# A change to a kernel

A Trainium2 kernel in Tile. Each change is traced through the code before it is run; then its result is given, and at the end why.

## The kernel

This version passes the check below.

~~~python
from contextlib import ExitStack
import concourse.bass as bass
import concourse.tile as tile
from concourse import mybir
from concourse.masks import make_identity
from concourse._compat import with_exitstack
FP = mybir.dt.float32
AF = mybir.ActivationFunctionType
ALU = mybir.AluOpType
AX = mybir.AxisListType
P = 128
N = 64
D = 512
K = D // P
H = 8
TT = 2
T = TT * P
EPS = 1e-5
@with_exitstack
def kernel_body(ctx: ExitStack, tc: tile.TileContext, a: dict, out: bass.AP):
    nc = tc.nc
    x_d, adj_d, adjT_d = a["x"], a["adj"], a["adjT"]
    n_tok = x_d.shape[0]
    n_blk = n_tok // T
    const = ctx.enter_context(tc.tile_pool(name="const", bufs=1))
    wpool = ctx.enter_context(tc.tile_pool(name="weights", bufs=1))
    big = ctx.enter_context(tc.tile_pool(name="big", bufs=2))
    med = ctx.enter_context(tc.tile_pool(name="med", bufs=3))
    small = ctx.enter_context(tc.tile_pool(name="small", bufs=4))
    ps_tr = ctx.enter_context(tc.tile_pool(name="ps_tr", bufs=2, space=bass.MemoryType.PSUM))
    ps_mm = ctx.enter_context(tc.tile_pool(name="ps_mm", bufs=3, space=bass.MemoryType.PSUM))
    ps_sc = ctx.enter_context(tc.tile_pool(name="ps_sc", bufs=2, space=bass.MemoryType.PSUM))
    ps_sm = ctx.enter_context(tc.tile_pool(name="ps_sm", bufs=1, space=bass.MemoryType.PSUM))
    def load(b: int):
        x = big.tile([P, TT, D], FP, tag="x", name=f"x_{b}", bufs=3)
        nc.sync.dma_start(x, x_d[b * T : (b + 1) * T, :].rearrange("(t p) d -> p t d", p=P))
        adj = med.tile([P, TT, N], FP, tag="adj", name=f"adj_{b}")
        nc.sync.dma_start(adj, adj_d[b * T : (b + 1) * T, :].rearrange("(t p) j -> p t j", p=P))
        adjT = med.tile([P, TT, N], FP, tag="adjT", name=f"adjT_{b}")
        nc.sync.dma_start(adjT, adjT_d[b * T : (b + 1) * T, :].rearrange("(t p) j -> p t j", p=P))
        return x, adj, adjT
    first = load(0)
    def weight(name: str, cols: int, engine):
        w = wpool.tile([P, K, cols], FP, tag=name, name=name)
        engine.dma_start(w, a[name].rearrange("(k p) o -> p k o", p=P))
        return w
    def column(name: str):
        c = const.tile([P, K], FP, tag=name, name=name)
        nc.scalar.dma_start(c, a[name])
        return c
    def row(name: str):
        r = const.tile([P, D], FP, tag=name, name=name)
        nc.scalar.dma_start(r, a[name].to_broadcast([P, D]))
        return r
    places = {"q": "L3_Wk2", "k": "L2_Wo", "qT": "L3_Wk0", "kT": "L3_Wk1"}
    def factor(ap, which: str, layer: int):
        w = wpool.tile([P, K, D], FP, tag=places[which], name=f"{which}_{layer}")
        nc.scalar.dma_start(w, ap.rearrange("(k p) o -> p k o", p=P))
        return w
    f0 = [factor(a["L0_Wqk"][:, i * D : (i + 1) * D], c, 0) for i, c in enumerate("qk")]
    w0v = weight("L0_Wv", D, nc.scalar)
    mcol = const.tile([P, n_tok // P], FP, tag="mcol", name="mcol")
    nc.scalar.dma_start(mcol, a["maskcol"])
    b1q, b1k, b1v = column("L1_bq"), column("L1_bk"), row("L1_bv")
    w1v = weight("L1_Wv", D, nc.scalar)
    b2q, b2k, b2v, b2o = column("L2_bq"), column("L2_bk"), row("L2_bv"), row("L2_bo")
    w2q, w2k, w2v = (weight(f"L2_W{c}", D, nc.scalar) for c in "qkv")
    ident = const.tile([P, P], FP, tag="ident", name="ident")
    make_identity(nc, ident)
    ones_bd = const.tile([P, P], FP, tag="ones_bd", name="ones_bd")
    nc.gpsimd.memset(ones_bd, 0.0)
    eye = const.tile([P, N], FP, tag="eye", name="eye")
    for g in range(2):
        h = slice(g * N, (g + 1) * N)
        nc.vector.memset(ones_bd[h, h], 1.0)
        nc.vector.tensor_copy(eye[h, :], ident[h, h])
    neghalf = const.tile([P, TT], FP, tag="neghalf", name="neghalf")
    nc.gpsimd.memset(neghalf, -0.5)
    msc = const.tile([P, n_tok // P], FP, tag="msc", name="msc")
    nc.vector.tensor_scalar(msc, mcol, float(D) ** -0.5, None, ALU.mult)
    n_bd = 4
    bds = []
    for i in range(n_bd):
        e = const.tile([P, TT, P], FP, tag=f"bd{i}", name=f"bd{i}")
        nc.gpsimd.memset(e, 0.0)
        bds.append(e)
    pbds = []
    for i in range(2):
        e = const.tile([P, TT, H // 2, P], FP, tag=f"pbd{i}", name=f"pbd{i}")
        nc.gpsimd.memset(e, 0.0)
        pbds.append(e)
    turn = [0]
    def next_bd():
        turn[0] += 1
        return bds[turn[0] % n_bd]
    def norm_T(x, name: str):
        stats = small.tile([P, TT, 6], FP, tag="stats", name=f"stats_{name}")
        mv = small.tile([P, TT, 2], FP, tag="mv", name=f"mv_{name}")
        for t in range(TT):
            nc.vector.bn_stats(stats[:, t, :], x[:, t, :])
            nc.vector.bn_aggr(mv[:, t, :], stats[:, t, :])
        ve = small.tile([P, TT], FP, tag="ve", name=f"ve_{name}")
        nc.vector.tensor_scalar(ve, mv[:, :, 1], EPS, None, ALU.add)
        rstd = small.tile([P, TT], FP, tag="rstd", name=f"rstd_{name}")
        nc.gpsimd.tensor_tensor(rstd, ve, neghalf, ALU.pow)
        nmr = small.tile([P, TT], FP, tag="nmr", name=f"nmr_{name}")
        nc.vector.scalar_tensor_tensor(nmr, mv[:, :, 0], -1.0, rstd, ALU.mult, ALU.mult)
        hT = big.tile([P, K, T], FP, tag="hT", name=f"hT_{name}")
        hs = []
        for t in range(TT):
            h = med.tile([P, D], FP, tag="h", name=f"h_{name}_{t}", bufs=6)
            hs.append(h)
            nc.scalar.activation(
                h, x[:, t, :], AF.Relu, bias=nmr[:, t : t + 1], scale=rstd[:, t : t + 1]
            )
            pt = ps_tr.tile([P, K, P], FP, tag="tr", name=f"tr_{name}_{t}")
            for k in range(K):
                nc.tensor.transpose(pt[:, k, :], h[:, k * P : (k + 1) * P], ident)
            nc.vector.tensor_copy(hT[:, :, t * P : (t + 1) * P], pt)
        return hs, hT
    def project_T(hT, w, col0: int, bias, tag: str, name: str):
        y = big.tile([P, K, T], FP, tag=tag, name=f"{tag}_{name}")
        per = D // T
        for m0 in range(0, K, per):
            pm = ps_mm.tile([P, per, T], FP, tag="mm", name=f"pm_{tag}_{name}_{m0}")
            for i in range(per):
                c = col0 + (m0 + i) * P
                for k in range(K):
                    nc.tensor.matmul(
                        pm[:, i, :], w[:, k, c : c + P], hT[:, k, :],
                        start=(k == 0), stop=(k == K - 1),
                    )
            ys = y[:, m0 : m0 + per, :]
            if bias is None:
                nc.scalar.copy(ys, pm)
            else:
                for i in range(per):
                    nc.scalar.activation(
                        ys[:, i, :], pm[:, i, :], AF.Identity,
                        bias=bias[:, m0 + i : m0 + i + 1],
                    )
        return y
    def project(hT, w, t: int, name: str, stop: bool = True):
        pm = ps_mm.tile([P, D], FP, tag="mm", name=f"pm_{name}_{t}")
        for k in range(K):
            nc.tensor.matmul(
                pm, hT[:, k, t * P : (t + 1) * P], w[:, k, :],
                start=(k == 0), stop=stop and k == K - 1,
            )
        return pm
    def products(uT, vT, name: str):
        ps = ps_sc.tile([P, TT, N], FP, tag="sc", name=f"sc_{name}")
        for t in range(TT):
            for g in range(2):
                c = slice(t * P + g * N, t * P + (g + 1) * N)
                for k in range(K):
                    nc.tensor.matmul(
                        ps[g * N : (g + 1) * N, t, :], uT[:, k, c], vT[:, k, c],
                        start=(k == 0), stop=(k == K - 1),
                    )
        return ps
    def graph_sums(e, cols: int, name: str):
        ps = ps_sm.tile([P, cols], FP, tag="sm", name=f"sm_{name}")
        nc.tensor.matmul(ps, ones_bd, e, start=True, stop=True)
        return ps
    def normalised_bd(e, eps: float, name: str):
        den = graph_sums(e.rearrange("p t i -> p (t i)"), TT * N, name)
        r = small.tile([P, TT, N], FP, tag="r", name=f"r_{name}", bufs=2)
        rf = r.rearrange("p t i -> p (t i)")
        if eps:
            nc.vector.tensor_scalar(rf, den, eps, None, ALU.add)
            nc.vector.reciprocal(rf, rf)
        else:
            nc.vector.reciprocal(rf, den)
        bd = next_bd()
        for g in range(2):
            h = slice(g * N, (g + 1) * N)
            nc.vector.tensor_tensor(bd[h, :, h], e[h], r[h], ALU.mult)
        return bd
    def transposed(w, which: str, layer: int):
        wT = wpool.tile([P, K, D], FP, tag=places[f"{which}T"], name=f"{which}T_{layer}")
        for m in range(K):
            pt = ps_tr.tile([P, K, P], FP, tag="tr", name=f"tw_{which}{layer}_{m}")
            for k in range(K):
                nc.tensor.transpose(pt[:, k, :], w[:, k, m * P : (m + 1) * P], ident)
            nc.vector.tensor_copy(wT[:, m, :], pt.rearrange("p k i -> p (k i)"))
        return wT
    def folded(aT, bT, layer: int):
        m = wpool.tile([P, K, D], FP, tag=f"fold{layer}", name=f"fold{layer}")
        for i in range(K):
            pm = ps_mm.tile([P, D], FP, tag="mm", name=f"pf_{layer}_{i}")
            for k in range(K):
                nc.tensor.matmul(
                    pm, aT[:, k, i * P : (i + 1) * P], bT[:, k, :],
                    start=(k == 0), stop=(k == K - 1),
                )
            nc.scalar.copy(m[:, i, :], pm)
        return m
    made0, made1 = [], []
    def setup0():
        qT, kT = (transposed(w, c, 0) for w, c in zip(f0, "qk"))
        return (folded(qT, kT, 0),)
    def setup1():
        qT, kT = (transposed(factor(a[f"L1_W{c}"], c, 1), c, 1) for c in "qk")
        m = folded(kT, qT, 1)
        pu = ps_sm.tile([P, K], FP, tag="sm", name="pu1")
        for i in range(K):
            for k in range(K):
                nc.tensor.matmul(
                    pu[:, i : i + 1], qT[:, k, i * P : (i + 1) * P], b1k[:, k : k + 1],
                    start=(k == 0), stop=(k == K - 1),
                )
        u = const.tile([P, K], FP, tag="u1", name="u1")
        nc.vector.tensor_copy(u, pu)
        bqr = med.tile([P, K, P], FP, tag="pT", name="bqr", bufs=2)
        nc.vector.tensor_copy(bqr, b1q.unsqueeze(2).to_broadcast([P, K, P]))
        pc = ps_mm.tile([P, D], FP, tag="mm", name="pc1")
        for k in range(K):
            nc.tensor.matmul(pc, bqr[:, k, :], kT[:, k, :], start=(k == 0), stop=(k == K - 1))
        c = const.tile([P, D], FP, tag="c1", name="c1")
        nc.scalar.copy(c, pc)
        pd = ps_sm.tile([P, 1], FP, tag="sm", name="pd1")
        for k in range(K):
            nc.tensor.matmul(
                pd, bqr[:, k, :], b1k[:, k : k + 1], start=(k == 0), stop=(k == K - 1)
            )
        d = const.tile([P, 1], FP, tag="d1", name="d1")
        nc.vector.tensor_copy(d, pd)
        return m, u, c, d, weight("L2_Wo", D, nc.scalar), [
            weight(f"L3_Wk{i}", D, nc.scalar) for i in range(3)
        ]
    def layer0(b: int, x, adjT):
        hs, hT = norm_T(x, f"0_{b}")
        if not made0:
            made0.extend(setup0())
        (m0,) = made0
        bd = next_bd()
        for g in range(2):
            h = slice(g * N, (g + 1) * N)
            nc.gpsimd.tensor_tensor(
                bd[h, :, h],
                adjT[h],
                mcol[h, b * TT : (b + 1) * TT].unsqueeze(2).to_broadcast([N, TT, N]),
                ALU.mult,
            )
        w = small.tile([P, TT], FP, tag="w", name=f"w_{b}")
        for t in range(TT):
            pa = ps_mm.tile([P, D], FP, tag="mm", name=f"pa_{b}_{t}")
            nc.tensor.matmul(pa, bd[:, t, :], hs[t], start=True, stop=True)
            agg = med.tile([P, D], FP, tag="agg", name=f"agg_{b}_{t}", bufs=2)
            nc.scalar.copy(agg, pa)
            pg = project(hT, m0, t, f"g0_{b}")
            nc.vector.scalar_tensor_tensor(
                agg, pg, msc[:, b * TT + t : b * TT + t + 1], agg, ALU.mult, ALU.mult,
                accum_out=w[:, t : t + 1],
            )
        wd = small.tile([P, TT, N], FP, tag="e", name=f"wd_{b}")
        nc.vector.tensor_tensor(
            wd,
            eye.unsqueeze(1).to_broadcast([P, TT, N]),
            w.unsqueeze(2).to_broadcast([P, TT, N]),
            ALU.mult,
        )
        wrow = graph_sums(wd.rearrange("p t i -> p (t i)"), TT * N, f"w_{b}")
        mx = small.tile([P, TT], FP, tag="mx0", name=f"mx0_{b}")
        nc.vector.tensor_reduce(
            mx, wrow.rearrange("p (t i) -> p t i", t=TT), AX.X, ALU.max
        )
        nc.vector.tensor_tensor(w, w, mx, ALU.subtract)
        ex = small.tile([P, TT], FP, tag="ex", name=f"ex_{b}")
        nc.scalar.activation(ex, w, AF.Exp)
        tot = graph_sums(ex, TT, f"t_{b}")
        att = small.tile([P, TT], FP, tag="att", name=f"att_{b}")
        nc.vector.reciprocal(att, tot)
        nc.vector.tensor_tensor(att, att, ex, ALU.mult)
        for t in range(TT):
            pv = project(hT, w0v, t, f"v0_{b}")
            nc.vector.scalar_tensor_tensor(
                x[:, t, :], pv, att[:, t : t + 1], x[:, t, :], ALU.mult, ALU.add
            )
    def values(hT, w, bias, name: str):
        v = big.tile([P, TT, D], FP, tag="v", name=f"v_{name}")
        for t in range(TT):
            pv = project(hT, w, t, f"v_{name}")
            nc.vector.tensor_tensor(v[:, t, :], pv, bias, ALU.add)
        return v
    def layer1(b: int, x, adjT):
        hs, hT = norm_T(x, f"1_{b}")
        if not made1:
            made1.extend(setup1())
        m1, u1, c1, d1 = made1[:4]
        gT = project_T(hT, m1, 0, u1, "qT", f"1_{b}")
        be = small.tile([P, TT], FP, tag="be", name=f"be_{b}")
        for t in range(TT):
            hc = med.tile([P, D], FP, tag="agg", name=f"hc_{b}_{t}", bufs=2)
            nc.vector.scalar_tensor_tensor(
                hc, hs[t], 1.0, c1, ALU.mult, ALU.mult, accum_out=be[:, t : t + 1]
            )
        nc.vector.tensor_scalar(be, be, d1, None, ALU.add)
        s = products(gT, hT, f"1_{b}")
        v = values(hT, w1v, b1v, f"1_{b}")
        e = small.tile([P, TT, N], FP, tag="e", name=f"e1_{b}")
        for t in range(TT):
            nc.scalar.activation(e[:, t, :], s[:, t, :], AF.Exp, bias=be[:, t : t + 1])
        nc.vector.tensor_tensor(e, e, adjT, ALU.mult)
        bd = normalised_bd(e, 0.0, f"1_{b}")
        for t in range(TT):
            po = ps_mm.tile([P, D], FP, tag="mm", name=f"po1_{b}_{t}")
            nc.tensor.matmul(po, bd[:, t, :], v[:, t, :], start=True, stop=True)
            nc.vector.tensor_tensor(x[:, t, :], po, x[:, t, :], ALU.add)
    def layer2(b: int, x, adj):
        hq = H // 2
        _, hT = norm_T(x, f"2_{b}")
        qT = project_T(hT, w2q, 0, b2q, "qT", f"2_{b}")
        kT = project_T(hT, w2k, 0, b2k, "kT", f"2_{b}")
        ss = [
            ps_sc.tile([P, TT, hq, N], FP, tag="sc", name=f"s2_{b}_{par}") for par in range(2)
        ]
        for t in range(TT):
            for c in range(hq):
                for g in range(2):
                    tok = slice(t * P + g * N, t * P + (g + 1) * N)
                    for par in range(2):
                        f = slice(par * N, (par + 1) * N)
                        nc.tensor.matmul(
                            ss[par][g * N : (g + 1) * N, t, c, :],
                            qT[f, c, tok], kT[f, c, tok],
                            start=True, stop=True,
                        )
        v = values(hT, w2v, b2v, f"2_{b}")
        for t in range(TT):
            nc.gpsimd.tensor_tensor(x[:, t, :], x[:, t, :], b2o, ALU.add)
        for par in range(2):
            e = med.tile([P, TT, hq, N], FP, tag="e2", name=f"e2_{b}_{par}", bufs=2)
            nc.vector.tensor_tensor(
                e, ss[par], adj.unsqueeze(2).to_broadcast([P, TT, hq, N]), ALU.mult
            )
            mx = small.tile([P, TT, hq], FP, tag="mx2", name=f"mx2_{b}_{par}")
            nc.vector.tensor_reduce(mx, e, AX.X, ALU.max)
            nc.vector.tensor_tensor(
                e, e, mx.unsqueeze(3).to_broadcast([P, TT, hq, N]), ALU.subtract
            )
            nc.scalar.activation(e, e, AF.Exp, scale=0.25)
            r = small.tile([P, TT, hq], FP, tag="r2", name=f"r2_{b}_{par}")
            nc.vector.tensor_reduce(r, e, AX.X, ALU.add)
            nc.vector.reciprocal(r, r)
            for g in range(2):
                h = slice(g * N, (g + 1) * N)
                nc.gpsimd.tensor_tensor(
                    pbds[par][h, :, :, h],
                    e[h],
                    r[h].unsqueeze(3).to_broadcast([N, TT, hq, N]),
                    ALU.mult,
                )
        w2o = made1[4]
        cT = big.tile([P, K, T], FP, tag="hT", name=f"cT_{b}")
        for t in range(TT):
            pc = ps_mm.tile([P, hq, P], FP, tag="mm", name=f"pc_{b}_{t}")
            for par in range(2):
                pt = ps_tr.tile([P, hq, P], FP, tag="tr", name=f"tr2_{b}_{t}_{par}")
                for c in range(hq):
                    nc.tensor.transpose(pt[:, c, :], pbds[par][:, t, c, :], ident)
                pT = med.tile([P, hq, P], FP, tag="pT", name=f"pT_{b}_{t}_{par}", bufs=2)
                nc.scalar.copy(pT, pt)
                for c in range(hq):
                    f = (2 * c + par) * N
                    nc.tensor.matmul(
                        pc[par * N : (par + 1) * N, c, :],
                        v[:, t, f : f + N], pT[:, c, :],
                        start=True, stop=True,
                    )
            nc.scalar.copy(cT[:, :, t * P : (t + 1) * P], pc)
        for t in range(TT):
            po = project(cT, w2o, t, f"o2_{b}")
            nc.vector.tensor_tensor(x[:, t, :], po, x[:, t, :], ALU.add)
    def setup3():
        aw = const.tile([P, K, 2], FP, tag="aw", name="aw")
        nc.sync.dma_start(aw, a["L3_aw"])
        bv = const.tile([P, K], FP, tag="bv3", name="bv3")
        nc.sync.dma_start(bv, a["L3_bv"])
        ab = const.tile([P, 1], FP, tag="ab", name="ab")
        nc.sync.dma_start(ab, a["L3_ab"].to_broadcast([P, 1]))
        halves = []
        for i in range(2):
            w = big.tile([P, K // 2, D], FP, tag="v", name=f"w3vT_{i}")
            nc.sync.dma_start(
                w,
                a["L3_WvT"][i * D // 2 : (i + 1) * D // 2, :].rearrange("(k p) o -> p k o", p=P),
            )
            halves.append(w)
        pu = ps_sm.tile([P, K, 2], FP, tag="sm", name="pu")
        for m in range(K):
            for k in range(K):
                nc.tensor.matmul(
                    pu[:, m, :],
                    halves[k // 2][:, k % 2, m * P : (m + 1) * P],
                    aw[:, k, :],
                    start=(k == 0), stop=(k == K - 1),
                )
        u = const.tile([P, K, 2], FP, tag="u", name="u")
        nc.vector.tensor_copy(u, pu)
        ui = const.tile([P, K, P], FP, tag="ui", name="ui")
        nc.vector.tensor_copy(ui, u[:, :, 1:2].to_broadcast([P, K, P]))
        bvr = med.tile([P, K, P], FP, tag="pT", name="bvr", bufs=2)
        nc.vector.tensor_copy(bvr, bv.unsqueeze(2).to_broadcast([P, K, P]))
        pc = ps_sm.tile([P, 2], FP, tag="sm", name="pc3")
        for k in range(K):
            nc.tensor.matmul(pc, bvr[:, k, :], aw[:, k, :], start=(k == 0), stop=(k == K - 1))
        cc = small.tile([P, 2], FP, tag="cc", name="cc", bufs=1)
        nc.vector.tensor_copy(cc, pc)
        c3 = const.tile([P, 1], FP, tag="c3", name="c3")
        nc.vector.tensor_tensor(c3, cc[:, 0:1], cc[:, 1:2], ALU.add)
        nc.vector.tensor_tensor(c3, c3, ab, ALU.add)
        bs = const.tile([P, D], FP, tag="bs", name="bs")
        nc.sync.dma_start(bs, a["L3_bk"][0:1, :].to_broadcast([P, D]))
        for i in range(1, 3):
            bi = med.tile([P, D], FP, tag="agg", name=f"bk{i}", bufs=2)
            nc.sync.dma_start(bi, a["L3_bk"][i : i + 1, :].to_broadcast([P, D]))
            nc.gpsimd.tensor_tensor(bs, bs, bi, ALU.add)
        return u, ui, c3, bs
    made3 = []
    def layer3(b: int, x, adjT):
        _, hT = norm_T(x, f"3_{b}")
        if not made3:
            made3.extend(setup3())
        u, ui, c3, bs = made3
        w3 = made1[5]
        pj = ps_sm.tile([P, TT], FP, tag="sm", name=f"pj_{b}")
        for t in range(TT):
            for k in range(K):
                nc.tensor.matmul(
                    pj[:, t : t + 1], hT[:, k, t * P : (t + 1) * P], u[:, k, 0:1],
                    start=(k == 0), stop=(k == K - 1),
                )
        sj = small.tile([P, TT], FP, tag="sj", name=f"sj_{b}")
        nc.vector.tensor_scalar(sj, pj, c3, None, ALU.add)
        pi = ps_sc.tile([P, TT, P], FP, tag="sc", name=f"pi_{b}")
        for k in range(K):
            nc.tensor.matmul(
                pi.rearrange("p t i -> p (t i)"), ui[:, k, :], hT[:, k, :],
                start=(k == 0), stop=(k == K - 1),
            )
        z = small.tile([P, TT, N], FP, tag="e", name=f"z_{b}")
        for g in range(2):
            h = slice(g * N, (g + 1) * N)
            nc.vector.tensor_tensor(
                z[h], pi[h, :, h], sj[h].unsqueeze(2).to_broadcast([N, TT, N]), ALU.add
            )
        e = small.tile([P, TT, N], FP, tag="e", name=f"e3_{b}")
        nc.vector.scalar_tensor_tensor(e, z, 0.2, z, ALU.mult, ALU.max)
        nc.scalar.activation(e, e, AF.Exp)
        nc.vector.tensor_tensor(e, e, adjT, ALU.mult)
        bd = normalised_bd(e, 1e-12, f"3_{b}")
        y = [None] * TT
        for i in (2, 1, 0):
            for t in range(TT):
                pm = project(hT, w3[i], t, f"y{i}_{b}", stop=(i == 2))
                if i < 2:
                    nc.tensor.matmul(pm, bd[:, t, :], y[t], start=False, stop=True)
                y[t] = med.tile([P, D], FP, tag="y", name=f"y{i}_{b}_{t}", bufs=4)
                if i:
                    nc.scalar.copy(y[t], pm)
                else:
                    nc.vector.tensor_tensor(y[t], pm, bs, ALU.add)
        for t in range(TT):
            nc.vector.scalar_tensor_tensor(
                x[:, t, :], y[t], 0.0, x[:, t, :], ALU.max, ALU.add
            )
        nc.sync.dma_start(out[b * T : (b + 1) * T, :].rearrange("(t p) d -> p t d", p=P), x)
    for b0 in range(0, n_blk, 2):
        pair = [(b, first if b == 0 else load(b)) for b in (b0, b0 + 1)]
        for b, (x, adj, adjT) in pair:
            layer0(b, x, adjT)
        for b, (x, adj, adjT) in pair:
            layer1(b, x, adjT)
        for b, (x, adj, adjT) in pair:
            layer2(b, x, adj)
        for b, (x, adj, adjT) in pair:
            layer3(b, x, adjT)
def _laid_out(i):
    def column(b):
        return b.reshape(K, P).T
    x = i["x"]
    g, n, d = x.shape
    return {
        "x": x.reshape(g * n, d),
        "adj": i["adj"].reshape(g * n, n),
        "adjT": i["adj"].transpose(0, 2, 1).reshape(g * n, n),
        "nodemask": i["nodemask"],
        "maskcol": i["nodemask"].reshape(g * n // P, P).T,
        "L0_Wqk": i["L0_gnn_Wqk"],
        "L0_Wv": i["L0_gnn_Wv"],
        "L1_Wq": i["L1_gnn_Wq_w"].T,
        "L1_Wk": i["L1_gnn_Wk_w"].T,
        "L1_Wv": i["L1_gnn_Wv_w"].T,
        "L1_bq": column(i["L1_gnn_Wq_b"]),
        "L1_bk": column(i["L1_gnn_Wk_b"]),
        "L1_bv": i["L1_gnn_Wv_b"].reshape(1, D),
        "L2_Wq": i["L2_gnn_Wq"].T,
        "L2_Wk": i["L2_gnn_Wk"].T,
        "L2_Wv": i["L2_gnn_Wv"].T,
        "L2_Wo": i["L2_gnn_Wo"].T,
        "L2_bq": column(i["L2_gnn_bq"]),
        "L2_bk": column(i["L2_gnn_bk"]),
        "L2_bv": i["L2_gnn_bv"].reshape(1, D),
        "L2_bo": i["L2_gnn_bo"].reshape(1, D),
        "L3_WvT": i["L3_gnn_Wv"].T,
        "L3_bv": column(i["L3_gnn_bv"]),
        "L3_aw": i["L3_gnn_aw"].reshape(2, K, P).transpose(2, 1, 0),
        "L3_ab": i["L3_gnn_ab"].reshape(1, 1),
        "L3_Wk0": i["L3_gnn_Wk"][0],
        "L3_Wk1": i["L3_gnn_Wk"][1],
        "L3_Wk2": i["L3_gnn_Wk"][2],
        "L3_bk": i["L3_gnn_bk"],
    }
def kernel(**inputs):
    import numpy as _np
    import concourse.bacc as _bacc
    import concourse.tile as _tile
    from concourse import mybir as _mybir
    from concourse.bass_utils import run_bass_kernel_spmd as _run
    nc = _bacc.Bacc("TRN2", target_bir_lowering=False, num_devices=1)
    arrays, args = {}, {}
    for name, v in _laid_out({k: _np.asarray(v) for k, v in inputs.items()}).items():
        v = _np.ascontiguousarray(v)
        arrays[f"in_{name}_dram"] = v
        args[name] = nc.dram_tensor(
            f"in_{name}_dram", v.shape, _mybir.dt.from_np(v.dtype), kind="ExternalInput"
        ).ap()
    shape = inputs["x"].shape
    out = nc.dram_tensor("out_0_dram", (shape[0] * shape[1], shape[2]), FP, kind="ExternalOutput").ap()
    with _tile.TileContext(nc) as tc:
        kernel_body(tc, args, out)
    r = _run(nc, [arrays], core_ids=[0])
    return r.results[0]["out_0_dram"].reshape(shape)
~~~

## The check

Each version is built for the chip and then run in the instruction-level simulator with its race detector on. The run must end, and the outputs must be finite and agree with the reference within bounds. A version can fail by a data race, a semaphore race, a deadlock, NaN or inf, wrong values, a read of memory that it has not written, or a refusal by the build. The simulator fills memory that was never written with NaN and refuses most reads of bytes that still belong to an earlier tile. Tile gives a tile its slot at its first write; tiles of one tag take their slots in the order in which the code first writes them, while other ready work may be reordered; a deadlock over slots is found when the kernel is built.

## Change 1, to the kernel above

~~~diff
--- before.py
+++ after.py
@@ -34,11 +34,13 @@
     def load(b: int):
         x = big.tile([P, TT, D], FP, tag="x", name=f"x_{b}", bufs=3)
         nc.sync.dma_start(x, x_d[b * T : (b + 1) * T, :].rearrange("(t p) d -> p t d", p=P))
-        adj = med.tile([P, TT, N], FP, tag="adj", name=f"adj_{b}")
-        nc.sync.dma_start(adj, adj_d[b * T : (b + 1) * T, :].rearrange("(t p) j -> p t j", p=P))
+        adjq = med.tile([P, TT, 2, N], FP, tag="adjq", name=f"adjq_{b}")
+        aq = adj_d[b * T : (b + 1) * T, :].rearrange("(t g q) j -> q t g j", g=2, q=N)
+        for g in range(2):
+            nc.sync.dma_start(adjq[g * N : (g + 1) * N], aq)
         adjT = med.tile([P, TT, N], FP, tag="adjT", name=f"adjT_{b}")
         nc.sync.dma_start(adjT, adjT_d[b * T : (b + 1) * T, :].rearrange("(t p) j -> p t j", p=P))
-        return x, adj, adjT
+        return x, adjq, adjT
     first = load(0)
     def weight(name: str, cols: int, engine):
         w = wpool.tile([P, K, cols], FP, tag=name, name=name)
@@ -84,11 +86,6 @@
         e = const.tile([P, TT, P], FP, tag=f"bd{i}", name=f"bd{i}")
         nc.gpsimd.memset(e, 0.0)
         bds.append(e)
-    pbds = []
-    for i in range(2):
-        e = const.tile([P, TT, H // 2, P], FP, tag=f"pbd{i}", name=f"pbd{i}")
-        nc.gpsimd.memset(e, 0.0)
-        pbds.append(e)
     turn = [0]
     def next_bd():
         turn[0] += 1
@@ -308,14 +305,12 @@
             po = ps_mm.tile([P, D], FP, tag="mm", name=f"po1_{b}_{t}")
             nc.tensor.matmul(po, bd[:, t, :], v[:, t, :], start=True, stop=True)
             nc.vector.tensor_tensor(x[:, t, :], po, x[:, t, :], ALU.add)
-    def layer2(b: int, x, adj):
+    def layer2(b: int, x, adjq):
         hq = H // 2
         _, hT = norm_T(x, f"2_{b}")
         qT = project_T(hT, w2q, 0, b2q, "qT", f"2_{b}")
         kT = project_T(hT, w2k, 0, b2k, "kT", f"2_{b}")
-        ss = [
-            ps_sc.tile([P, TT, hq, N], FP, tag="sc", name=f"s2_{b}_{par}") for par in range(2)
-        ]
+        ss = [ps_sc.tile([P, hq, 2, N], FP, tag="sc", name=f"s2_{b}_{t}") for t in range(TT)]
         for t in range(TT):
             for c in range(hq):
                 for g in range(2):
@@ -323,53 +318,56 @@
                     for par in range(2):
                         f = slice(par * N, (par + 1) * N)
                         nc.tensor.matmul(
-                            ss[par][g * N : (g + 1) * N, t, c, :],
-                            qT[f, c, tok], kT[f, c, tok],
+                            ss[t][f, c, g, :], qT[f, c, tok], kT[f, c, tok],
                             start=True, stop=True,
                         )
         v = values(hT, w2v, b2v, f"2_{b}")
         for t in range(TT):
             nc.gpsimd.tensor_tensor(x[:, t, :], x[:, t, :], b2o, ALU.add)
-        for par in range(2):
-            e = med.tile([P, TT, hq, N], FP, tag="e2", name=f"e2_{b}_{par}", bufs=2)
+        pTs = []
+        for t in range(TT):
+            e = med.tile([P, hq, 2, N], FP, tag="e2", name=f"e2_{b}_{t}", bufs=4)
             nc.vector.tensor_tensor(
-                e, ss[par], adj.unsqueeze(2).to_broadcast([P, TT, hq, N]), ALU.mult
-            )
-            mx = small.tile([P, TT, hq], FP, tag="mx2", name=f"mx2_{b}_{par}")
+                e, ss[t], adjq[:, t].unsqueeze(1).to_broadcast([P, hq, 2, N]), ALU.mult
+            )
+            mx = small.tile([P, hq, 2], FP, tag="mx2", name=f"mx2_{b}_{t}")
             nc.vector.tensor_reduce(mx, e, AX.X, ALU.max)
             nc.vector.tensor_tensor(
-                e, e, mx.unsqueeze(3).to_broadcast([P, TT, hq, N]), ALU.subtract
+                e, e, mx.unsqueeze(3).to_broadcast([P, hq, 2, N]), ALU.subtract
             )
             nc.scalar.activation(e, e, AF.Exp, scale=0.25)
-            r = small.tile([P, TT, hq], FP, tag="r2", name=f"r2_{b}_{par}")
+            r = small.tile([P, hq, 2], FP, tag="r2", name=f"r2_{b}_{t}")
             nc.vector.tensor_reduce(r, e, AX.X, ALU.add)
             nc.vector.reciprocal(r, r)
-            for g in range(2):
-                h = slice(g * N, (g + 1) * N)
-                nc.gpsimd.tensor_tensor(
-                    pbds[par][h, :, :, h],
-                    e[h],
-                    r[h].unsqueeze(3).to_broadcast([N, TT, hq, N]),
-                    ALU.mult,
+            p = med.tile([P, hq, 2, N], FP, tag="e2", name=f"p2_{b}_{t}", bufs=4)
+            nc.gpsimd.tensor_tensor(
+                p, e, r.unsqueeze(3).to_broadcast([P, hq, 2, N]), ALU.mult
+            )
+            pt = ps_tr.tile([P, hq, P], FP, tag="tr", name=f"tr2_{b}_{t}")
+            for c in range(hq):
+                nc.tensor.transpose(
+                    pt[:, c, :], p[:, c].rearrange("p g j -> p (g j)"), ident
                 )
+            pT = med.tile([P, hq, P], FP, tag="pT", name=f"pT_{b}_{t}", bufs=2)
+            nc.scalar.copy(pT, pt)
+            pTs.append(pT)
+        pcs = [ps_mm.tile([P, hq, TT, N], FP, tag="mm", name=f"pc_{b}_{g}") for g in range(2)]
+        for t in range(TT):
+            for c in range(hq):
+                for par in range(2):
+                    f = (2 * c + par) * N
+                    for g in range(2):
+                        h = slice(g * N, (g + 1) * N)
+                        nc.tensor.matmul(
+                            pcs[g][par * N : (par + 1) * N, c, t, :],
+                            v[h, t, f : f + N], pTs[t][h, c, par * N : (par + 1) * N],
+                            start=True, stop=True,
+                        )
+        cT = big.tile([P, K, T], FP, tag="hT", name=f"cT_{b}")
+        cg = cT.rearrange("p c (t g q) -> p c t g q", t=TT, g=2)
+        for g in range(2):
+            nc.scalar.copy(cg[:, :, :, g, :], pcs[g])
         w2o = made1[4]
-        cT = big.tile([P, K, T], FP, tag="hT", name=f"cT_{b}")
-        for t in range(TT):
-            pc = ps_mm.tile([P, hq, P], FP, tag="mm", name=f"pc_{b}_{t}")
-            for par in range(2):
-                pt = ps_tr.tile([P, hq, P], FP, tag="tr", name=f"tr2_{b}_{t}_{par}")
-                for c in range(hq):
-                    nc.tensor.transpose(pt[:, c, :], pbds[par][:, t, c, :], ident)
-                pT = med.tile([P, hq, P], FP, tag="pT", name=f"pT_{b}_{t}_{par}", bufs=2)
-                nc.scalar.copy(pT, pt)
-                for c in range(hq):
-                    f = (2 * c + par) * N
-                    nc.tensor.matmul(
-                        pc[par * N : (par + 1) * N, c, :],
-                        v[:, t, f : f + N], pT[:, c, :],
-                        start=True, stop=True,
-                    )
-            nc.scalar.copy(cT[:, :, t * P : (t + 1) * P], pc)
         for t in range(TT):
             po = project(cT, w2o, t, f"o2_{b}")
             nc.vector.tensor_tensor(x[:, t, :], po, x[:, t, :], ALU.add)
@@ -388,19 +386,19 @@
                 a["L3_WvT"][i * D // 2 : (i + 1) * D // 2, :].rearrange("(k p) o -> p k o", p=P),
             )
             halves.append(w)
-        pu = ps_sm.tile([P, K, 2], FP, tag="sm", name="pu")
-        for m in range(K):
+        us = []
+        for s in range(2):
+            awr = med.tile([P, K, P], FP, tag="pT", name=f"awr{s}", bufs=2)
+            nc.vector.tensor_copy(awr, aw[:, :, s : s + 1].to_broadcast([P, K, P]))
+            pu = ps_mm.tile([P, D], FP, tag="mm", name=f"pu{s}")
             for k in range(K):
                 nc.tensor.matmul(
-                    pu[:, m, :],
-                    halves[k // 2][:, k % 2, m * P : (m + 1) * P],
-                    aw[:, k, :],
+                    pu, awr[:, k, :], halves[k // 2][:, k % 2, :],
                     start=(k == 0), stop=(k == K - 1),
                 )
-        u = const.tile([P, K, 2], FP, tag="u", name="u")
-        nc.vector.tensor_copy(u, pu)
-        ui = const.tile([P, K, P], FP, tag="ui", name="ui")
-        nc.vector.tensor_copy(ui, u[:, :, 1:2].to_broadcast([P, K, P]))
+            u = const.tile([P, D], FP, tag=f"u{s}", name=f"u{s}")
+            nc.scalar.copy(u, pu)
+            us.append(u)
         bvr = med.tile([P, K, P], FP, tag="pT", name="bvr", bufs=2)
         nc.vector.tensor_copy(bvr, bv.unsqueeze(2).to_broadcast([P, K, P]))
         pc = ps_sm.tile([P, 2], FP, tag="sm", name="pc3")
@@ -417,35 +415,39 @@
             bi = med.tile([P, D], FP, tag="agg", name=f"bk{i}", bufs=2)
             nc.sync.dma_start(bi, a["L3_bk"][i : i + 1, :].to_broadcast([P, D]))
             nc.gpsimd.tensor_tensor(bs, bs, bi, ALU.add)
-        return u, ui, c3, bs
+        return us, c3, bs
     made3 = []
     def layer3(b: int, x, adjT):
-        _, hT = norm_T(x, f"3_{b}")
+        hs, hT = norm_T(x, f"3_{b}")
         if not made3:
             made3.extend(setup3())
-        u, ui, c3, bs = made3
+        us, c3, bs = made3
         w3 = made1[5]
-        pj = ps_sm.tile([P, TT], FP, tag="sm", name=f"pj_{b}")
-        for t in range(TT):
-            for k in range(K):
-                nc.tensor.matmul(
-                    pj[:, t : t + 1], hT[:, k, t * P : (t + 1) * P], u[:, k, 0:1],
-                    start=(k == 0), stop=(k == K - 1),
+        sij = small.tile([P, 2, TT], FP, tag="sij", name=f"sij_{b}")
+        for s in (1, 0):
+            for t in range(TT):
+                hu = med.tile([P, D], FP, tag="hu", name=f"hu_{b}_{s}_{t}", bufs=2)
+                nc.vector.scalar_tensor_tensor(
+                    hu, hs[t], 1.0, us[s], ALU.mult, ALU.mult,
+                    accum_out=sij[:, s, t : t + 1],
                 )
+        di = small.tile([P, TT, N], FP, tag="e", name=f"di_{b}")
+        nc.vector.tensor_tensor(
+            di,
+            eye.unsqueeze(1).to_broadcast([P, TT, N]),
+            sij[:, 1, :].unsqueeze(2).to_broadcast([P, TT, N]),
+            ALU.mult,
+        )
+        pi = graph_sums(di.rearrange("p t i -> p (t i)"), TT * N, f"i_{b}")
         sj = small.tile([P, TT], FP, tag="sj", name=f"sj_{b}")
-        nc.vector.tensor_scalar(sj, pj, c3, None, ALU.add)
-        pi = ps_sc.tile([P, TT, P], FP, tag="sc", name=f"pi_{b}")
-        for k in range(K):
-            nc.tensor.matmul(
-                pi.rearrange("p t i -> p (t i)"), ui[:, k, :], hT[:, k, :],
-                start=(k == 0), stop=(k == K - 1),
-            )
+        nc.vector.tensor_scalar(sj, sij[:, 0, :], c3, None, ALU.add)
         z = small.tile([P, TT, N], FP, tag="e", name=f"z_{b}")
-        for g in range(2):
-            h = slice(g * N, (g + 1) * N)
-            nc.vector.tensor_tensor(
-                z[h], pi[h, :, h], sj[h].unsqueeze(2).to_broadcast([N, TT, N]), ALU.add
-            )
+        nc.vector.tensor_tensor(
+            z,
+            pi.rearrange("p (t i) -> p t i", t=TT),
+            sj.unsqueeze(2).to_broadcast([P, TT, N]),
+            ALU.add,
+        )
         e = small.tile([P, TT, N], FP, tag="e", name=f"e3_{b}")
         nc.vector.scalar_tensor_tensor(e, z, 0.2, z, ALU.mult, ALU.max)
         nc.scalar.activation(e, e, AF.Exp)
@@ -469,13 +471,13 @@
         nc.sync.dma_start(out[b * T : (b + 1) * T, :].rearrange("(t p) d -> p t d", p=P), x)
     for b0 in range(0, n_blk, 2):
         pair = [(b, first if b == 0 else load(b)) for b in (b0, b0 + 1)]
-        for b, (x, adj, adjT) in pair:
+        for b, (x, adjq, adjT) in pair:
             layer0(b, x, adjT)
-        for b, (x, adj, adjT) in pair:
+        for b, (x, adjq, adjT) in pair:
             layer1(b, x, adjT)
-        for b, (x, adj, adjT) in pair:
-            layer2(b, x, adj)
-        for b, (x, adj, adjT) in pair:
+        for b, (x, adjq, adjT) in pair:
+            layer2(b, x, adjq)
+        for b, (x, adjq, adjT) in pair:
             layer3(b, x, adjT)
 def _laid_out(i):
     def column(b):
~~~

### Trace

1. The hunks, in order.
 - `load`: `adj` [P,2,64] becomes `adjq` [P,2,2,64], tag `adjq`, three slots, filled by two DMAs, one per partition half.
 - Constants: both `pbds` tiles and their memsets go.
 - `layer2` scores: `ss` is now indexed by `t`, shape [P,4,2,64], tag `sc`, output partitions chosen by `par`.
 - `layer2` softmax: tag `e2` gets four slots, there is a new tile `p`, and one transpose group per `t` feeds `pT`.
 - `layer2` context: `pcs[g]` in tag `mm`, then strided copies into `cT`.
 - `setup3`: `pu` moves to `mm`; `u` and `ui` go; `const.tile([P, D], ..., tag=f"u{s}")` arrives for s = 0, 1.
 - `layer3`: `hs` is kept, tiles `hu`, `sij` and `di` are added, and `graph_sums` gives `pi`.
 - The closing loop only renames.

2. `adjq`. The source is `"(t g q) j -> q t g j"`, 64 × 2 × 2 × 64, and `adjq[g*N:(g+1)*N]` has the same shape. Both halves, 0..63 and 64..127, are written. Partition par*64+q then holds row (t,g,q), which does not depend on par. All 128 partitions have a writer before the multiply in `layer2`.

3. Scores. For t=0, c=0, g=0, par=1: `qT[64:128, 0, 0:64]` against `kT` of the same rows gives a 64×64 block on output partitions 64..127, slot [c=0, g=0]. The last trip, t=1, c=3, g=1, par=1, uses tokens 192..255. Every element of the bank (4·2·64 = 512 fp32) gets one matmul with `start=True`. No sum is kept over several matmuls, so clearing written-bits harms nothing.

4. Do two row tiles now collide in one bank? par=0 uses array rows 0..63 and output partitions 0..63; par=1 uses rows 64..127 and partitions 64..127. Both write `ss[t]`. The Trainium skill's PSUM page quotes the vendor that different row tiles may not access one bank at the same time, while the measured error is for one bank and one 32-partition quadrant. The quadrants here are {0,1} and {2,3}. The quoted rule leaves a residual risk; the measurement does not show a collision for this case.

5. Softmax and transposes. `e` is [par q, c, g, j], and `mx` and `r` are [P,4,2], reduced over j. `p` on gpsimd reads and writes SBUF only. `p[:, c]` flattened to (g j) transposes into partitions (g j) and columns (par q). Tag `e2` sees e, p, e, p for one block, which fits four slots. `pT` has two slots for two live tiles, `pTs[0]` and `pTs[1]`, and both are released by the matmuls that follow.

6. Context. `v[h, t, f:f+N]` and `pTs[t][h, c, par*64:...]` start on the same partition. The output lands at `pcs[g][par half, c, t, :]`. Each g is a row tile with its own bank. The copy to `cg[:, :, :, g, :]` maps (c,t,q) to token t*128+g*64+q, which is the old order. Two of the three `mm` slots are held, then freed before `project`. Correct.

7. `setup3` arithmetic. `awr` replicates column s of `aw`, and `halves[k//2][:, k%2, :]` supplies 512 columns, so `pu` is the row of u on every partition. In `layer3`, s=0 gives sj and s=1 gives si through `eye` and `ones_bd`, matching the former roles of `u[:, k, 0:1]` and `ui`. Values agree. Four `hu` tiles rotate through two slots without later readers.

8. Space. const is about 20,096 B. Weights are 11 tags × 8,192 = 90,112. big: 12,288 + 4 × 8,192 = 45,056. med: 3,072+1,536+12,288+4,096+8,192+4,096+8,192+4,096 = 45,568. small is about 5,024. The total is about 205,856 B, under about 208 KiB with roughly 7 KB left. PSUM stays at 2+3+2+1 = 8 banks.

9. New names. Is `u0` or `u1` already in use in `const`? `setup1` holds `u = const.tile([P, K], FP, tag="u1", name="u1")`. `const` has `bufs=1`. The new loop at s=1 asks for tag `"u1"`, [P, 512], in the same pool. One slot, sized to the larger tile, now serves both. (Step 8 counted it once, correctly.)

10. Who still reads the first `u1`? `m1, u1, c1, d1 = made1[:4]` and `project_T(hT, m1, 0, u1, ...)` run in `layer1` of every block. The second `u1` is first written in `layer3(0)`, by `nc.scalar.copy(u, pu)`. Its slot is free only when every accessor of the first has finished.

11. First pair: `layer1(0)` and `layer1(1)` come before `layer3(0)`, so with only two blocks the reuse would be orderly. With a second pair, `layer1(2)` and `layer1(3)` also read the first tile, and come later in code.

12. Can `layer1(2)` run ahead of `layer3(0)`? Tag `hT` has two slots in code order: 3_0, 3_1, 0_2, 0_3, 1_2. `hT` 3_0 is released only after `project(hT, w3[i], ...)` for i = 2, 1, 0. The trips with i < 2 occupy `mm` slots until `bd` arrives, and `bd` needs `z`, hence `us[1]`. `hT` 0_2 therefore waits for 3_0, 1_2 follows it, and the copy to `us[1]` waits for 1_2's readers of the old `u1`. That is a closed ring. `x` also ties block 3 to the release of block 0.

13. Block count. `n_blk = n_tok // T`, and the input shape is not printed. Three `x` slots for pairs of two, and the stepped loop `range(0, n_blk, 2)`, point to more than one pair.

14. Forecast. The two-row-tile bank in step 4 is only possible and would show in simulation. The slot ring over `u1` is certain on every schedule once a second pair exists, and appears at the build, so it comes first. With just one pair the version would probably pass. A deadlock is expected.

Verdict before the run: it deadlocks (chance of passing: 10 in 100).

### Result

The version deadlocked.

~~~text
DeadlockException: Deadlock detected!
Tile x_3_1396 (needed by I-1397, InstDMACopy from kernel.py::36) is waiting for a slot of tag 'x' of pool 'big' (bufs=3); all of that tag's slots are held by x_0_82, x_1_143, x_2_1389.
Tile adjT_3_1401 (needed by I-1402, InstDMACopy from kernel.py::42) is waiting for a slot of tag 'adjT' of pool 'med' (bufs=3); all of that tag's slots are held by adjT_0_87, adjT_1_148, adjT_2_1394.
Tile adjq_5_2406 (needed by I-2407, InstDMACopy from kernel.py::40) is waiting for a slot of tag 'adjq' of pool 'med' (bufs=3); all of that tag's slots are held by adjq_2_1391, adjq_3_1398, adjq_4_2399.
Tile u1_1184 (needed by I-1185, InstTensorCopy from kernel.py::400) is waiting for a slot of tag 'u1' (without tag= or offset=, a tile's tag is its name) of pool 'const' (bufs=1); all of that tag's slots are held by u1_506.
Tile pm_y0_0_0_1264 (needed by I-1265, InstMatmult from kernel.py::143) is waiting for a slot of tag 'mm' of pool 'ps_mm' (bufs=3); all of that tag's slots are held by pm_y1_0_0_1248, pm_y1_0_1_1256, pu1_1179.
Tile hT_0_2_1415 (needed by I-1423, InstTensorCopy from kernel.py::116) is waiting for a slot of tag 'hT' of pool 'big' (bufs=2); all of that tag's slots are held by hT_3_0_1141, hT_3_1_1295.
If the tiles on a line above must be live at the same time, raise bufs= for their tag or give some of them another tag.
  line 534, in kernel: with _tile.TileContext(nc) as tc:
~~~

## Trying a fix

Steps 9 to 12 found it: `u1_1184`, the `setup3` tile, waits for the only slot of tag `u1` in `const`, held by `u1_506` from `setup1`. The lines for `pm_y0_0_0_1264` and `hT_0_2_1415` are the ring. The rows need tags of their own.

~~~diff
--- before.py
+++ after.py
@@ -397,5 +397,5 @@
                     start=(k == 0), stop=(k == K - 1),
                 )
-            u = const.tile([P, D], FP, tag=f"u{s}", name=f"u{s}")
+            u = const.tile([P, D], FP, tag=f"us{s}", name=f"us{s}")
             nc.scalar.copy(u, pu)
             us.append(u)
~~~

Tags `us0` and `us1` occur nowhere else in `const`, so both `setup3` rows and the `setup1` bias stay live for every later block. The former `u1` slot shrinks to 16 bytes before padding, which adds little to step 8's total of about 205,856 bytes. What remains is the bank shared by two row tiles in step 4, in disjoint quadrants, and values that no run has yet compared. Both look sound. Chance of passing: 88 in 100.

The patched version passed the check.

The run confirms that separate tags remove the deadlock, and that the space, the values and the rest of the change pass the check; the patched version was not run on a chip. The patch cures the fault for the check. It adds no order and gives up no part of the change, only a little space in `const`. Giving the `setup1` tile another tag would serve as well. The bank shared by two row tiles was not refused, which does not settle it for a chip.

## Why change 1 failed

The rule comes from the code and the message: one tag with one slot holds one live tile, and the next tile of that tag waits until every reader of the earlier one has finished. If such a reader stands in a later block, behind slots that wait for the new tile, the ring is closed. Before the change `setup3` used the tag `"u"`, which no other tile of `const` had.

On a chip. The build stops while the instructions are being ordered, so no program exists and nothing reaches a chip.

The trace in hindsight. The forecast of a deadlock was right. Steps 9 to 12 decided it and hold. The terms of step 8 add up to 205,856 B, and PSUM to 8 banks. With six blocks or more `mcol` and `msc` are slightly larger than the constant term allows, which the word "about" and the 7 KB margin cover. The patched version was built, so its space suffices.

Step 13 rested on a guess, since the input shape is not printed. The message settles it: it names `adjq_5`, so there are at least six blocks. That one pair alone would pass is not run.

The doubt in step 4, two row tiles writing one bank in different quadrants, is not settled. The patched version keeps those lines and passes, but a simulator pass decides nothing about the chip here. Step 14 says that such a clash would show in simulation; nothing printed supports that.

To carry over. When a change adds a tile whose tag is built by an f-string, expand the string for every trip and compare it with all tags of that pool. With `bufs=1`, a match with a tile that later blocks still read can close a ring.
